# A change to a kernel

A Trainium2 kernel in raw Bass. Each change is traced through the code before it is run; then its result is given, and at the end why.

## The inputs

The reference program's inputs, by name, type and shape:

~~~text
r_bottom_mlp_out: float32 [2048, 128]
ids: int32 [2048, 27]
tbl_0: float32 [1000, 128]
tbl_1: float32 [12500, 128]
tbl_2: float32 [1000, 128]
tbl_3: float32 [1000, 128]
tbl_4: float32 [125000, 128]
tbl_5: float32 [1000, 128]
tbl_6: float32 [1250, 128]
tbl_7: float32 [1250, 128]
tbl_8: float32 [1000, 128]
tbl_9: float32 [1250, 128]
tbl_10: float32 [1000, 128]
tbl_11: float32 [12500, 128]
tbl_12: float32 [1000, 128]
tbl_13: float32 [12500, 128]
tbl_14: float32 [1000, 128]
tbl_15: float32 [1250, 128]
tbl_16: float32 [1250, 128]
tbl_17: float32 [1000, 128]
tbl_18: float32 [1000, 128]
tbl_19: float32 [12500, 128]
tbl_20: float32 [1250, 128]
tbl_21: float32 [1250, 128]
tbl_22: float32 [1250, 128]
tbl_23: float32 [12500, 128]
tbl_24: float32 [1000, 128]
tbl_25: float32 [1250, 128]
tbl_26: float32 [1000, 128]
W_top1: float32 [607, 512]
b_top1: float32 [512]
W_top2: float32 [512, 256]
b_top2: float32 [256]
W_top3: float32 [256, 1]
~~~

## The kernel

This version passes the check below. Parts that the changes do not touch are left out, as marked.

~~~python
import concourse.bass as bass
from concourse import mybir
from contextlib import ExitStack
BATCH, FEATURES, D = 2048, 27, 128
SMALL_VOCAB = 1000
ONEHOT_TABLES = 12
BLOCK, HALF, TILE = 512, 256, 128
BLOCKS, HALVES, TILES = BATCH // BLOCK, BATCH // HALF, BLOCK // TILE
FIRST, LAST, END = 0, BLOCKS - 1, HALVES - 1
PAD = 32
GROUP = 4
J = HALF // GROUP
PG = FEATURES - 1
PAIRS = FEATURES * PG // 2
CHUNK_AT = (0, 120, 231, 351)
CHUNKS = tuple(b - a for a, b in zip(CHUNK_AT, CHUNK_AT[1:]))
CHUNK = max(CHUNKS)
H1, H2 = 512, 256
HIGH, LOW = 0, 1
def is_at(i, h):
    return isinstance(i, int) and i == h
def slots(vocabs):
    onehot = [f for f in range(FEATURES) if vocabs[f] == SMALL_VOCAB][:ONEHOT_TABLES]
    gathered = [f for f in range(FEATURES) if f not in onehot]
    return gathered, onehot
def pair_rows(order):
    rows = []
    for f in range(1, FEATURES):
        for g in range(f):
            a, b = max(order[f], order[g]), min(order[f], order[g])
            rows.append(D + a * (a - 1) // 2 + b)
    return rows
def pair_reads():
    reads = []
    for n in range(PG):
        at = n * (n + 1) // 2
        c = [at < edge for edge in CHUNK_AT[1:]].index(True)
        cuts = (0, 16, n + 1) if n + 1 in (17, 19, 23) else (0, n + 1)
        for a, b in zip(cuts, cuts[1:]):
            reads.append((n, c, at - CHUNK_AT[c] + a, a, b))
    return reads
def dlrm_tower(nc, bottom, ids, ids_onehot, tables, w_bottom_a, w_pairs, w_bottom_b, b1, w2, b2, w3, scratch, out):
    fp32, fp32r, i32 = mybir.dt.float32, mybir.dt.float32r, mybir.dt.int32
    ALU = mybir.AluOpType
    ACT = mybir.ActivationFunctionType
    gathered, onehot = slots([t.shape[0] for t in tables])
    NG, NO = len(gathered), len(onehot)
    VB = 8
    VP = SMALL_VOCAB // VB
    VP_A = VP // 16 * 16
    FQ = 4
    TQ = (NG + FQ - 1) // FQ
    ID_SLOTS = 3
    HOT_SLOTS = 4
    PIECES = 4
    PIECE = BLOCK // PIECES
    PER_SLOT = NO // ID_SLOTS
    assert TQ == 4 and VP <= 128 and NO == 12
    HOTS = NO * VB
    HOTS_INSIDE = HOTS - NO
# ... lines 61 to 68 left out
    BUILDS = len(plan)
    BUILD_BANKS, GRAM_BANKS = 2, 4
    banks = [use[1] % BUILD_BANKS if use[0] == "hot" else
             BUILD_BANKS + use[2] % GRAM_BANKS if use[1] < 3 else (use[2] + NO) % BUILD_BANKS for use in plan]
    def bank_slots(u):
        return range(u * FQ, min((u + 1) * FQ, NG))
    def nth(*use):
        return plan.index(use)
    def used_count(i, a):
        return HOTS_INSIDE * i + a - a // VB + 1
    JT = TILE // GROUP
    DUO = GROUP // 2
    STRIP = DUO * PAD
    GB = JT // 4
    TILE_GRAMS = 2
    GRAMS = TILE_GRAMS * TILES
    GM = STRIP + DUO * FEATURES - 1
    EB = JT // 2
    GR = (GROUP - 1) * PAD + PG
    RB = 4
    RG = (PG + RB - 1) // RB
    M1, M2 = H1 // 128, H2 // 128
    reads = pair_reads()
    READS = len(reads)
    CHUNK_READS = [len([r for r in reads if r[1] == c]) for c in range(3)]
    DENSE = M1 + M2 + 1
    TAIL = RG + 3
    ctx = ExitStack()
    with ctx:
        def sb(name, shape, dt):
            return ctx.enter_context(nc.sbuf_tensor(name, shape, dt))
        def sem(name):
            return ctx.enter_context(nc.semaphore(name))
        def here():
            return (nc.sbuf_base + 31) // 32 * 32
        def over(name, shape, dt, at):
            return nc.alloc_sbuf_tensor_at(name, shape, dt, offset=at)
        WORD = 4
        embT_at = here()
# ... lines 108 to 110 left out
        raw = [over(f"raw{q}", [128, VB * D], fp32, table_at + (2 * q + LOW) * VB * D * WORD) for q in range(NO)]
        hot_at = here()
        hot = sb("hot", [128, HOT_SLOTS, BLOCK], fp32r)
        botT_at = here()
        botT = sb("botT", [128, 2, HALF], fp32r)
        bot = over("bot", [128, HALF], fp32, botT_at + LOW * HALF * WORD)
        pairT_at = here()
        pairT = sb("pairT", [CHUNK, 2, 3, HALF], fp32r)
        pairX = over("pairX", [CHUNK, 3, HALF], fp32, pairT_at + LOW * 3 * HALF * WORD)
        h2 = over("h2", [128, M2, HALF], fp32, pairT_at)
        h1_at = here()
        h1 = sb("h1", [128, M1, HALF], fp32)
        y = over("y", [1, HALF], fp32, h1_at)
        gram_at = here()
        gram = sb("gram", [GM, DUO, PG, JT], fp32)
        gram_end = over("gram_end", [GR, PG, J], fp32, gram_at)
        w1b_more = over("w1b_more", [128, H1], fp32, gram_at)
        w1p_at = here()
        w1p = sb("w1p", [CHUNK, 2, 3, H1], fp32r)
        w1p_raw = over("w1p_raw", [CHUNK, 3, H1], fp32, w1p_at + LOW * 3 * H1 * WORD)
        w1b_at = here()
        w1b = sb("w1b", [128, 2, H1], fp32r)
        w1b_raw = over("w1b_raw", [128, H1], fp32, w1b_at + LOW * H1 * WORD)
        w2s = sb("w2s", [128, M1, H2], fp32)
        w3s = sb("w3s", [128, M2], fp32)
        b1s = sb("b1s", [128, M1], fp32)
# ... lines 137 to 140 left out
        vocab_i = sb("vocab_i", [128, 1], i32)
        vocab = sb("vocab", [128, 1], fp32)
        ident = sb("ident", [128, 128], fp32)
        end_botT = over("end_botT", [128, 2, HALF], fp32r, hot_at)
        end_bot = over("end_bot", [128, HALF], fp32, hot_at + LOW * HALF * WORD)
        KIB = 1024
        packed = over("packed", [J, GROUP, PAIRS], fp32, embT_at)
        end_pairT = over("end_pairT", [CHUNK, 2, 3, HALF], fp32r, embT_at + 6 * KIB)
        end_h1 = over("end_h1", [128, M1, HALF], fp32, embT_at + 12 * KIB)
        end_h2 = over("end_h2", [128, M2, HALF], fp32, embT_at + 16 * KIB)
        end_y = over("end_y", [1, HALF], fp32, embT_at + 18 * KIB)
        ps_build = [ctx.enter_context(nc.psum_tensor(f"ps_build{i}", [128, 512], fp32)) for i in range(BUILD_BANKS)]
        ps_gram = [ctx.enter_context(nc.psum_tensor(f"ps_gram{i}", [128, 1024], fp32)) for i in range(2)]
        ps_dense = [ctx.enter_context(nc.psum_tensor(f"ps_dense{i}", [128, 512], fp32)) for i in range(2)]
        consts_made = sem("consts_made")
        weights_in = sem("weights_in")
# ... lines 157 to 160 left out
        bot_in = sem("bot_in")
        gram_out = sem("gram_out")
        pairs_in = [sem(f"pairs_in{c}") for c in range(3)]
        table_high = sem("table_high")
        table_low = sem("table_low")
        w1b_added = sem("w1b_added")
        weights_high = sem("weights_high")
        weights_low = sem("weights_low")
        loads_begun = sem("loads_begun")
        gathers_begun = sem("gathers_begun")
        gather_sent = sem("gather_sent")
# ... lines 172 to 176 left out
        gram_dve = sem("gram_dve")
        gram_act = sem("gram_act")
        densed = sem("densed")
        bot_high = sem("bot_high")
        bot_low = sem("bot_low")
        pair_high = sem("pair_high")
        pair_low = sem("pair_low")
        h1_made = sem("h1_made")
        dense_act = sem("dense_act")
        end_bot_in = sem("end_bot_in")
        end_bot_high = sem("end_bot_high")
        end_bot_low = sem("end_bot_low")
        end_densed = sem("end_densed")
        end_pair_high = sem("end_pair_high")
        end_pair_low = sem("end_pair_low")
        end_h1_made = sem("end_h1_made")
        end_act = sem("end_act")
        pack_dve = sem("pack_dve")
# ... lines 195 to 198 left out
        WEIGHT_LOADS = 7
        TILE_OUT = 16 * GROUP
        def gram_piece(b):
            src = gram_banks[b][0:GM, 0:GB * DUO * PG].rearrange("p (g c) -> p c g", g=GB)
            return gram.rearrange("p k n j -> p (k n) j")[:, :, b * GB:(b + 1) * GB], src
        def end_piece(t, b):
            src = gram_banks[2 * t + b][0:GR, 0:EB * PG].rearrange("p (g n) -> p n g", n=PG)
            return gram_end[:, :, t * JT + b * EB:t * JT + (b + 1) * EB], src
        gram_banks = [b[:, h * 512:(h + 1) * 512] for b in ps_gram for h in (0, 1)]
        end_ring = gram_banks + ps_build
        def build_at(s):
            return (ps_build + gram_banks)[banks[s]]
        def dense_at(w):
            return ps_dense[w % 2]
        def end_at(w):
            return end_ring[w % len(end_ring)]
        def pack_pieces(u):
            for n in range(u * RB, min((u + 1) * RB, PG)):
                f = n + 1
                at = f * (f - 1) // 2
                src = end_at(u)[0:J, (n % RB) * 128:(n % RB + 1) * 128]
                yield packed[0:J, :, at:at + f], src.rearrange("p (k g) -> p k g", k=GROUP)[:, :, 0:f]
        block = ctx.enter_context(nc.Block())
        @block.sync
        def _(sp):
            def load_idx(s, t0, t1):
                src = ids.rearrange("(t p) f -> p t f", p=TILE)
                sp.dma_start(idx[:, t0:t1, :], src[:, t0:t1, :]).then_inc(idx_in[s], 16)
            def load_ids(n):
                src = ids_onehot[n:n + 1, 0:BLOCK]
                sp.dma_start(id_raw[:, n % ID_SLOTS, :], src.broadcast_to([128, BLOCK])).then_inc(id_in[n % ID_SLOTS], 16)
            def load_id_piece(i, n, p):
                if p == 0:
                    ids_free(i, n)
                src = ids_onehot[n:n + 1, i * BLOCK + p * PIECE:i * BLOCK + (p + 1) * PIECE]
                dst = id_raw[:, n % ID_SLOTS, p * PIECE:(p + 1) * PIECE]
                sp.dma_start(dst, src.broadcast_to([128, PIECE])).then_inc(id_in[n % ID_SLOTS], 16)
            def pace(i, g):
                if g < (TILES - 1) * NG or i < LAST:
                    sp.wait_ge(gather_sent, NG * (TILES * i + 1) + g + 1)
            def load_table(q):
                src = tables[onehot[q]].rearrange("(p v) d -> p (v d)", v=VB)
                sp.dma_start(raw[q][0:VP_A, :], src[0:VP_A, :]).then_inc(raw_in[q], 16)
                sp.dma_start(raw[q][VP_A:VP, :], src[VP_A:VP, :]).then_inc(raw_in[q], 16)
            def ids_free(i, n):
                h, m = (i, n - ID_SLOTS) if n >= ID_SLOTS else (i - 1, [m for m in range(NO) if m % ID_SLOTS == n][-1])
                sp.wait_ge(hot_made, HOTS * h + VB * (m + 1))
                sp.sem_inc(loads_begun, 1)
            def dense_free(h):
                if not is_at(h, 0):
                    sp.wait_ge(densed, DENSE * (h - 1) + M1)
            def load_bottom(h, at):
                dense_free(h)
                sp.sem_inc(loads_begun, 1)
                sp.dma_start(bot[:, :], bottom[:, bass.ds(at, HALF)]).then_inc(bot_in, 16)
            def write_gram(i, t):
                sp.wait_ge(gram_dve, GRAMS * i + TILE_GRAMS * (t + 1))
                sp.wait_ge(gram_act, GRAMS * i + TILE_GRAMS * (t + 1))
                sp.sem_inc(loads_begun, 1)
                for k in range(GROUP):
                    row = k // DUO * STRIP + k % DUO * FEATURES
                    src = gram[row:row + PG, k % DUO, :, :].rearrange("p n j -> p (n j)")
                    sp.dma_start(scratch[t * GROUP + k, :, :, :].rearrange("r n j -> r (n j)"), src).then_inc(gram_out, 16)
            def pairs_written(i, half):
                sp.wait_ge(gram_out, TILE_OUT * (TILES * i + 2 * half + 2))
                sp.sem_inc(loads_begun, 1)
            def read_pairs(half, s):
                src = scratch[half * 2 * GROUP:(half + 1) * 2 * GROUP, :, :, :].rearrange("g r n j -> r g n j")
                n, c, p, a, b = reads[s]
                sp.dma_start(pairX[p:p + b - a, c, :].rearrange("p (g j) -> p g j", j=JT),
                             src[a:b, :, n, :]).then_inc(pairs_in[c], 16)
            def store(h, at, src=y):
                sp.wait_ge(dense_act, (M2 + 1) * (h + 1))
                sp.sem_inc(loads_begun, 1)
                sp.dma_start(out[bass.ds(at, HALF), :].rearrange("b o -> o b"), src[:, :]).then_inc(out_done, 16)
            def one_block(i, at, more=True):
                a, b = 2 * i - 2, 2 * i - 1
                later = [(n, p) for n in range(ID_SLOTS, NO) for p in range(PIECES)]
                load_bottom(a, at - BLOCK)
                pairs_written(i - 1, 0)
                for s in range(READS):
                    pace(i, 7 * s // 8)
                    read_pairs(0, s)
                    load_id_piece(i, *later[s])
                for n, p in later[READS:]:
                    load_id_piece(i, n, p)
                load_bottom(b, at - HALF)
                pairs_written(i - 1, 1)
                for s in range(READS):
                    pace(i, 34 + 4 * s // 7)
                    read_pairs(1, s)
                store(a, at - BLOCK)
                for t in range(TILES if more else 2):
                    write_gram(i, t)
                    if more and t < ID_SLOTS:
                        for p in range(PIECES):
                            load_id_piece(i + 1, t, p)
# ... lines 296 to 331 left out
        def _(pool):
            nc.gpsimd.iota(vocab_i[:, :], pattern=[[1, 1]], base=0, channel_multiplier=VB).then_inc(consts_made, 1)
            nc.gpsimd.memset(ident[:, :], 0.0).then_inc(consts_made, 1)
            pool.wait_ge(consts_made, 2)
            nc.gpsimd.affine_select(out=ident[:, :], in_=ident[:, :], compare_op=ALU.not_equal, fill=1.0, base=0,
                                    pattern=[[-1, 128]], channel_multiplier=1).then_inc(consts_made, 1)
            def gather(i, t):
                for u in range(TQ):
                    h, before = (i, t - 2) if t >= 2 else (i - 1, t + 2)
                    if h >= 0:
                        pool.wait_ge(built, BUILDS * h + nth("rows", before, u) + 1)
                    pool.sem_inc(gathers_begun, 1)
                    for s in bank_slots(u):
                        f = gathered[s]
                        nc.gpsimd.indirect_dma_start(
                            rows[:, t % 2, s * D:(s + 1) * D], None, tables[f],
                            bass.IndirectOffsetOnAxis(idx[:, TILES * i + t, f:f + 1], 0)).then_inc(rows_in[t % 2][u], 16)
                        pool.sem_inc(gather_sent, 1)
            pool.wait_ge(idx_in[0], 16)
            gather(0, 0)
            pool.wait_ge(idx_in[1], 16)
            for t in range(1, TILES):
                gather(0, t)
            for i in range(1, BLOCKS):
                for t in range(TILES):
                    gather(i, t)
        @block.vector
        def _(dve):
            def low_part(dst, whole, high):
                return nc.vector.tensor_tensor(dst, whole, high.bitcast(fp32), ALU.subtract)
            def split_table(q):
                dve.wait_ge(table_high, q + 1)
                low_part(table[0:VP, q, LOW, :], raw[q][0:VP, :], table[0:VP, q, HIGH, :]).then_inc(table_low, 1)
            def make_hot(i, a):
                n, v = a // VB, a % VB
                s = n % ID_SLOTS
                shifted = id_raw[0:VP, s, :].bitcast(fp32)
                if v == 0:
                    use = n // ID_SLOTS + 1
                    dve.wait_ge(id_in[s], 16 * (use if i == FIRST else PER_SLOT + PIECES * (PER_SLOT * (i - 1) + use)))
                    nc.vector.tensor_scalar(shifted, id_raw[0:VP, s, :], vocab[0:VP, 0:1], None,
                                            ALU.subtract).then_inc(id_shifted, 1)
                    dve.wait_ge(id_shifted, NO * i + n + 1)
                if a >= HOT_SLOTS or not is_at(i, FIRST):
                    h, used = (i, a - HOT_SLOTS) if a >= HOT_SLOTS else (i - 1, a - HOT_SLOTS + HOTS)
                    if used % VB == VB - 1:
                        dve.wait_ge(built, BUILDS * h + nth("hot", used // VB) + 1)
                    else:
                        dve.wait_ge(hot_used, used_count(h, used))
                nc.vector.tensor_scalar(hot[0:VP, a % HOT_SLOTS, :], shifted, float(v), None,
                                        ALU.is_equal).then_inc(hot_made, 1)
            def empty_gram(i, t):
                if not (is_at(i, FIRST) and t == 0):
                    dve.wait_ge(gram_out, TILE_OUT * (TILES * i + t))
                for n in range(2):
                    dve.wait_ge(grammed[0], GRAMS * i + TILE_GRAMS * t + n + 1)
                    nc.vector.tensor_copy(*gram_piece(2 * n + 0)).then_inc(gram_dve, 1)
            def empty_end(t):
                if t == 0:
                    dve.wait_ge(gram_out, TILE_OUT * (TILES * LAST + 2))
                dve.wait_ge(grammed[0], GRAMS * LAST + 2 * TILE_GRAMS + t + 1)
                nc.vector.tensor_copy(*end_piece(t, 0)).then_inc(gram_dve, 1)
            def bottom_low(h):
                dve.wait_ge(bot_high, h + 1)
                low_part(botT[:, LOW, :], bot[:, :], botT[:, HIGH, :]).then_inc(bot_low, 1)
            def pairs_low(h):
                for c in range(3):
                    n = CHUNKS[c]
                    dve.wait_ge(pair_high, 3 * h + c + 1)
                    low_part(pairT[0:n, LOW, c, :], pairX[0:n, c, :], pairT[0:n, HIGH, c, :]).then_inc(pair_low, 1)
            def split_weights():
                dve.wait_ge(weights_in, 16 * WEIGHT_LOADS)
                nc.vector.tensor_tensor(w1b_raw[:, :], w1b_raw[:, :], w1b_more[:, :], ALU.add).then_inc(w1b_added, 1)
                dve.wait_ge(weights_high, 1)
                low_part(w1p[:, LOW, :, :], w1p_raw[:, :, :], w1p[:, HIGH, :, :]).then_inc(weights_low, 1)
                dve.wait_ge(weights_high, 2)
                low_part(w1b[:, LOW, :], w1b_raw[:, :], w1b[:, HIGH, :]).then_inc(weights_low, 1)
            def grams(i):
                empty_gram(i, 0)
                if i > FIRST:
                    bottom_low(2 * i - 1)
                    pairs_low(2 * i - 1)
                empty_gram(i, 1)
                make_hot(i + 1, 0)
                make_hot(i + 1, 1)
                empty_gram(i, 2)
                make_hot(i + 1, 2)
                make_hot(i + 1, 3)
                empty_gram(i, 3)
            def hots(i):
                for a in range(HOT_SLOTS, HOTS):
                    make_hot(i, a)
                    if a == VB * 9 - 1:
                        bottom_low(2 * i - 2)
                        pairs_low(2 * i - 2)
            dve.wait_ge(consts_made, 1)
            nc.vector.tensor_copy(vocab[:, :], vocab_i[:, :]).then_inc(dve_step, 1)
            dve.wait_ge(dve_step, 1)
            split_table(0)
            for n in range(NO):
                for v in range(VB):
                    make_hot(FIRST, n * VB + v)
                    if v == 3 and n + 1 < NO:
                        split_table(n + 1)
            split_weights()
            grams(FIRST)
            for i in range(1, LAST):
                hots(i)
                grams(i)
            hots(LAST)
            empty_gram(LAST, 0)
            bottom_low(2 * LAST - 1)
            pairs_low(2 * LAST - 1)
            empty_gram(LAST, 1)
            empty_end(0)
            dve.wait_ge(end_bot_high, 1)
            low_part(end_botT[:, LOW, :], end_bot[:, :], end_botT[:, HIGH, :]).then_inc(end_bot_low, 1)
            empty_end(1)
            for u in range(0, RG, 2):
                dve.wait_ge(end_densed, u + 1)
                for dst, src in pack_pieces(u):
                    last = nc.vector.tensor_copy(dst, src)
                last.then_inc(pack_dve, 1)
            for c in range(3):
                n = CHUNKS[c]
                dve.wait_ge(end_pair_high, c + 1)
                low_part(end_pairT[0:n, LOW, c, :], end_at(RG + c)[0:n, 0:HALF],
                         end_pairT[0:n, HIGH, c, :]).then_inc(end_pair_low, 1)
            bottom_low(END - 1)
            pairs_low(END - 1)
        @block.scalar
        def _(act):
            def load_weights():
                for dst, src in ((w1b_raw[:, :], w_bottom_a), (w1b_more[:, :], w_bottom_b),
                                 (w1p_raw[:, :, :], w_pairs.rearrange("(c p) h -> p c h", c=3)),
                                 (w2s[:, :, :], w2.rearrange("(c p) h -> p c h", p=128)),
                                 (w3s[:, :], w3), (b1s[:, :], b1), (b2s[:, :], b2)):
                    act.dma_start(dst, src).then_inc(weights_in, 16)
            def split_table(q):
                act.wait_ge(raw_in[q], 32)
                nc.scalar.copy(table[0:VP, q, HIGH, :], raw[q][0:VP, :]).then_inc(table_high, 1)
            def split_weights():
                act.wait_ge(weights_in, 16 * WEIGHT_LOADS)
                nc.scalar.copy(w1p[:, HIGH, :, :], w1p_raw[:, :, :]).then_inc(weights_high, 1)
                act.wait_ge(w1b_added, 1)
                nc.scalar.copy(w1b[:, HIGH, :], w1b_raw[:, :]).then_inc(weights_high, 1)
            def emb_hot(i, n):
                s = nth("hot", n)
                act.wait_ge(built, BUILDS * i + s + 1)
                nc.scalar.copy(embT[:, :, NG + n], build_at(s)[:, :]).then_inc(emb_done, 1)
            def emb_rows(i, t, u):
                s = nth("rows", t, u)
                n = len(bank_slots(u))
                act.wait_ge(built, BUILDS * i + s + 1)
                src = build_at(s)[:, 0:n * 128].rearrange("p (f b) -> p b f", f=n)
                nc.scalar.copy(embT[:, t * TILE:(t + 1) * TILE, u * FQ:u * FQ + n], src).then_inc(emb_done, 1)
            def empty_gram(i, t):
                if not (is_at(i, FIRST) and t == 0):
                    act.wait_ge(gram_out, TILE_OUT * (TILES * i + t))
                for n in range(2):
                    act.wait_ge(grammed[1], GRAMS * i + TILE_GRAMS * t + n + 1)
                    nc.scalar.copy(*gram_piece(2 * n + 1)).then_inc(gram_act, 1)
            def empty_end(t):
                if t == 0:
                    act.wait_ge(gram_out, TILE_OUT * (TILES * LAST + 2))
                act.wait_ge(grammed[1], GRAMS * LAST + 2 * TILE_GRAMS + t + 1)
                nc.scalar.copy(*end_piece(t, 1)).then_inc(gram_act, 1)
            def bottom_high(h):
                act.wait_ge(bot_in, 16 * (h + 1))
                nc.scalar.copy(botT[:, HIGH, :], bot[:, :]).then_inc(bot_high, 1)
            def pairs_high(h):
                for c in range(3):
                    n = CHUNKS[c]
                    act.wait_ge(pairs_in[c], 16 * CHUNK_READS[c] * (h + 1))
                    nc.scalar.copy(pairT[0:n, HIGH, c, :], pairX[0:n, c, :]).then_inc(pair_high, 1)
            def layer1(h, m):
                if m == 0 and not is_at(h, 0):
                    act.wait_ge(out_done, 16 * h)
                act.wait_ge(densed, DENSE * h + m + 1)
                nc.scalar.activation(h1[:, m, :], dense_at(m)[:, 0:HALF], ACT.Relu,
                                     bias=b1s[:, m:m + 1]).then_inc(h1_made, 1)
            def layer2(h, m):
                act.wait_ge(densed, DENSE * h + M1 + m + 1)
                nc.scalar.activation(h2[:, m, :], dense_at(M1 + m)[:, 0:HALF], ACT.Relu,
                                     bias=b2s[:, m:m + 1]).then_inc(dense_act, 1)
            def layer3(h):
                act.wait_ge(densed, DENSE * h + DENSE)
                bank = dense_at(M1 + M2)[0:1, 0:HALF]
                nc.scalar.copy(y[:, :].rearrange("p (t j k) -> p t k j", t=2, k=GROUP),
                               bank.rearrange("p (t k j) -> p t k j", t=2, k=GROUP)).then_inc(dense_act, 1)
            def one_block(i, dense):
                for use in order:
                    if use[0] == "hot":
                        emb_hot(i, use[1])
                        if is_at(i, FIRST):
                            if use[1] + 2 < NO:
                                split_table(use[1] + 2)
                            if use[1] == NO - 4:
                                load_weights()
                            if use[1] == NO - 1:
                                split_weights()
                    elif use[0] == "rows":
                        emb_rows(i, use[1], use[2])
                        if dense and use[1:] in ((1, 1), (3, 2)):
                            h = 2 * i - 2 + use[1] // 2
                            bottom_high(h)
                            pairs_high(h)
                    elif use[0] == "gram":
                        if is_at(i, LAST) and use[1] >= 2:
                            empty_end(use[1] - 2)
                        else:
                            empty_gram(i, use[1])
                    elif dense:
                        h = 2 * i - 2 + use[1]
                        if use[0] == "one":
                            layer1(h, 2 * use[2])
                            layer1(h, 2 * use[2] + 1)
                        elif use[0] == "two":
                            for m in range(M2):
                                layer2(h, m)
                        else:
                            layer3(h)
                    if is_at(i, LAST) and use == ("one", 1, 1):
                        act.wait_ge(end_bot_in, 16)
                        nc.scalar.copy(end_botT[:, HIGH, :], end_bot[:, :]).then_inc(end_bot_high, 1)
            split_table(0)
            split_table(1)
            one_block(FIRST, False)
# ... lines 560 to 562 left out
            for u in range(1, RG, 2):
                act.wait_ge(end_densed, u + 1)
                for dst, src in pack_pieces(u):
                    last = nc.scalar.copy(dst, src)
                last.then_inc(pack_act, 1)
            for c in range(3):
                n = CHUNKS[c]
                act.wait_ge(end_densed, RG + c + 1)
                nc.scalar.copy(end_pairT[0:n, HIGH, c, :], end_at(RG + c)[0:n, 0:HALF]).then_inc(end_pair_high, 1)
            bottom_high(END - 1)
            pairs_high(END - 1)
            for m in range(M1):
                act.wait_ge(end_densed, TAIL + m + 1)
                nc.scalar.activation(end_h1[:, m, :], end_at(TAIL + m)[:, 0:HALF], ACT.Relu,
                                     bias=b1s[:, m:m + 1]).then_inc(end_h1_made, 1)
            for m in range(M1):
                layer1(END - 1, m)
            for m in range(M2):
                act.wait_ge(end_densed, TAIL + M1 + m + 1)
                nc.scalar.activation(end_h2[:, m, :], end_at(TAIL + M1 + m)[:, 0:HALF], ACT.Relu,
                                     bias=b2s[:, m:m + 1]).then_inc(end_act, 1)
# ... lines 584 to 590 left out
        def _(pe):
            def build_bank(i, s):
                same = [n for n in range(BUILDS) if banks[n] == banks[s]]
                if s > same[0]:
                    pe.wait_ge(emb_done, BUILDS * i + same[same.index(s) - 1] + 1)
                elif not is_at(i, FIRST):
                    pe.wait_ge(emb_done, BUILDS * (i - 1) + same[-1] + 1)
                    if banks[s] >= BUILD_BANKS:
                        pe.wait_ge(gram_dve, GRAMS * i)
                        pe.wait_ge(gram_act, GRAMS * i)
                return build_at(s)
            def dense_bank(h, w):
                if w < 2:
                    if not is_at(h, 0):
                        pe.wait_ge(dense_act, (M2 + 1) * h - w)
                elif w < 2 + M1:
                    pe.wait_ge(h1_made, M1 * h + w - 1)
                else:
                    pe.wait_ge(dense_act, (M2 + 1) * h + 1)
                return dense_at(w)
            def end_bank(w):
                freed = w - len(end_ring)
                if 0 <= freed < RG:
                    pe.wait_ge(pack_act if freed % 2 else pack_dve, freed // 2 + 1)
                elif RG <= freed < TAIL:
                    pe.wait_ge(end_pair_low, freed - RG + 1)
                elif freed >= TAIL:
                    pe.wait_ge(end_h1_made, freed - TAIL + 1)
                return end_at(w)
            def onehot_unit(i, n):
                bank = build_bank(i, nth("hot", n))
                if is_at(i, FIRST):
                    pe.wait_ge(table_low, n + 1)
                for v in range(VB):
                    a = n * VB + v
                    pe.wait_ge(hot_made, HOTS * i + a + 1)
                    for bits in (HIGH, LOW):
                        last = nc.tensor.matmul(bank[:, :], table[0:VP, n, bits, v * D:(v + 1) * D],
                                                hot[0:VP, a % HOT_SLOTS, :],
                                                start=(v == bits == 0), stop=(v == VB - 1 and bits == LOW))
                    last.then_inc(built if v == VB - 1 else hot_used, 1)
            def transpose_rows(i, t, u):
                bank = build_bank(i, nth("rows", t, u))
                pe.wait_ge(rows_in[t % 2][u], 16 * len(bank_slots(u)) * (2 * i + t // 2 + 1))
                for f, s in enumerate(bank_slots(u)):
                    last = nc.tensor.transpose(bank[:, f * 128:(f + 1) * 128], rows[:, t % 2, s * D:(s + 1) * D], ident[:, :])
                last.then_inc(built, 1)
            def built_before(i, t):
                pe.wait_ge(emb_done, BUILDS * i + (BUILDS if t == 3 else BUILDS - TQ))
# ... lines 640 to 653 left out
            def end_products(t):
                built_before(LAST, t + 2)
                if t == 0:
                    pe.wait_ge(gram_dve, GRAMS * LAST + 2 * TILE_GRAMS)
                    pe.wait_ge(gram_act, GRAMS * LAST + 2 * TILE_GRAMS)
                for b in range(2):
                    for g in range(EB):
                        for k in range(GROUP):
                            x = embT[:, (t + 2) * TILE + (b * EB + g) * GROUP + k, :]
                            last = nc.tensor.matmul(gram_banks[2 * t + b][PAD * k:PAD * k + PG, g * PG:(g + 1) * PG],
                                                    x[:, 0:PG], x[:, 1:FEATURES], start=True, stop=True,
                                                    tile_position=(0, PAD * k))
                    last.then_inc(grammed[b], 1)
            def split_product(bank, w, x, first=False, end=False):
                for m, (a, b) in enumerate(((HIGH, HIGH), (HIGH, LOW), (LOW, HIGH))):
                    last = nc.tensor.matmul(bank, w(a), x(b), start=(first and m == 0), stop=(end and m == 2))
                return last
            def bottom_step(bank, x, m):
                split_product(bank, lambda a: w1b[:, a, m * 128:(m + 1) * 128], lambda b: x[:, b, :], first=True)
            def pairs_step(bank, x, m, c):
                n = CHUNKS[c]
                return split_product(bank, lambda a: w1p[0:n, a, c, m * 128:(m + 1) * 128], lambda b: x[0:n, b, c, :],
                                     end=(c == 2))
            def layer1(h, m):
                bank = dense_bank(h, m)[:, 0:HALF]
                if m == 0:
                    pe.wait_ge(bot_low, h + 1)
                if m == 0 and is_at(h, 0):
                    pe.wait_ge(weights_low, 2)
                bottom_step(bank, botT, m)
                for c in range(3):
                    if m == 0:
                        pe.wait_ge(pair_low, 3 * h + c + 1)
                    last = pairs_step(bank, pairT, m, c)
                last.then_inc(densed, 1)
            def layer2(h, m):
                bank = dense_bank(h, M1 + m)
                for c in range(M1):
                    if m == 0:
                        pe.wait_ge(h1_made, M1 * h + c + 1)
                    last = nc.tensor.matmul(bank[:, 0:HALF], w2s[:, c, m * 128:(m + 1) * 128], h1[:, c, :],
                                            start=(c == 0), stop=(c == M1 - 1))
                last.then_inc(densed, 1)
            def layer3(h):
                bank = dense_bank(h, M1 + M2)
                for c in range(M2):
                    pe.wait_ge(dense_act, (M2 + 1) * h + c + 1)
                    last = nc.tensor.matmul(bank[0:1, 0:HALF], w3s[:, c:c + 1], h2[:, c, :],
                                            start=(c == 0), stop=(c == M2 - 1))
                last.then_inc(densed, 1)
            def relayout():
                pe.wait_ge(gram_dve, GRAMS * LAST + 2 * TILE_GRAMS + 2)
                pe.wait_ge(gram_act, GRAMS * LAST + 2 * TILE_GRAMS + 2)
                for u in range(RG):
                    bank = end_bank(u)
                    for n in range(u * RB, min((u + 1) * RB, PG)):
                        last = nc.tensor.transpose(bank[0:J, (n % RB) * 128:(n % RB) * 128 + GR], gram_end[0:GR, n, :],
                                                   ident[0:GR, 0:GR])
                    last.then_inc(end_densed, 1)
            def pairs_back():
                pe.wait_ge(pack_dve, (RG + 1) // 2)
                pe.wait_ge(pack_act, RG // 2)
                for c in range(3):
                    bank = end_bank(RG + c)
                    for k in range(GROUP):
                        last = nc.tensor.transpose(bank[0:CHUNKS[c], k * J:(k + 1) * J],
                                                   packed[0:J, k, CHUNK_AT[c]:CHUNK_AT[c + 1]], ident[0:J, 0:J])
                    last.then_inc(end_densed, 1)
            def end_layer1():
                pe.wait_ge(end_bot_low, 1)
                for m in range(M1):
                    bottom_step(end_bank(TAIL + m)[:, 0:HALF], end_botT, m)
                for m in range(M1):
                    for c in range(3):
                        if m == 0:
                            pe.wait_ge(end_pair_low, c + 1)
                        last = pairs_step(end_at(TAIL + m)[:, 0:HALF], end_pairT, m, c)
                    last.then_inc(end_densed, 1)
            def end_layer2():
                for m in range(M2):
                    bank = end_bank(TAIL + M1 + m)
                    for c in range(M1):
                        if m == 0:
                            pe.wait_ge(end_h1_made, c + 1)
                        last = nc.tensor.matmul(bank[:, 0:HALF], w2s[:, c, m * 128:(m + 1) * 128], end_h1[:, c, :],
                                                start=(c == 0), stop=(c == M1 - 1))
                    last.then_inc(end_densed, 1)
            def end_layer3():
                bank = end_bank(TAIL + M1 + M2)
                for c in range(M2):
                    pe.wait_ge(end_act, c + 1)
                    last = nc.tensor.matmul(bank[0:1, 0:HALF], w3s[:, c:c + 1], end_h2[:, c, :],
                                            start=(c == 0), stop=(c == M2 - 1))
                last.then_inc(end_densed, 1)
            def one_block(i, dense):
                for use in order:
                    if use[0] == "hot":
                        onehot_unit(i, use[1])
                    elif use[0] == "rows":
                        transpose_rows(i, use[1], use[2])
                    elif use[0] == "gram":
                        if is_at(i, LAST) and use[1] >= 2:
                            end_products(use[1] - 2)
                        else:
                            pair_products(i, use[1])
                    elif dense:
                        h = 2 * i - 2 + use[1]
                        if use[0] == "one":
                            layer1(h, 2 * use[2])
                            layer1(h, 2 * use[2] + 1)
                        elif use[0] == "two":
                            for m in range(M2):
                                layer2(h, m)
                        else:
                            layer3(h)
# ... lines 769 to 787 left out
def kernel(**inputs):
# ... lines 789 to 800 left out
    w_pairs = _np.zeros((3, CHUNK, H1), w1.dtype)
# ... lines 802 to 816 left out
    def operand(name, a):
        a = _np.ascontiguousarray(a)
        arrays[name + "_dram"] = a
        return nc.dram_tensor(name + "_dram", a.shape, _mybir.dt.from_np(a.dtype), kind="ExternalInput").ap()
# ... lines 821 to 823 left out
    args["scratch"] = nc.dram_tensor("gram_dram", (TILES * GROUP, PG, PG, TILE // GROUP), _mybir.dt.float32, kind="Internal").ap()
    args["out"] = nc.dram_tensor("y_dram", (BATCH, 1), _mybir.dt.float32, kind="ExternalOutput").ap()
# ... lines 826 to 829 left out
~~~

## The check

Each version is built for the chip and then run in the instruction-level simulator with its race detector on. The run must end, and the outputs must be finite and agree with the reference within bounds. A version can fail by a data race, a semaphore race, a deadlock, NaN or inf, wrong values, a read of memory that it has not written, or a refusal by the build. The simulator fills memory that was never written with NaN and refuses most reads of bytes that still belong to an earlier tile. The race detector takes semaphore waits and drains, with what follows from them, as order. Queue order serves between TensorE's matmuls and transposes, except in the row-tile case below; on another engine it does not order a compute instruction's write after an earlier compute instruction's read, whatever the distance. It also counts as data races, when nothing orders them, two engines on one PSUM bank and 32-partition quadrant, reads included; two matmuls from different row tiles of one tiling mode into one bank and quadrant; and two Pool instructions in which different Q7 cores both read or both write the same 16 partitions, the cores being counted from each operand's start partition. A wait on an engine's compute instruction covers its earlier compute instructions. Most reads of SBUF or PSUM bytes last written under another tensor's name are refused, padding included.

## Change 1, to the kernel above

~~~diff
--- before.py
+++ after.py
@@ -111,13 +111,9 @@
         raw = [over(f"raw{q}", [128, VB * D], fp32, table_at + (2 * q + LOW) * VB * D * WORD) for q in range(NO)]
         hot_at = here()
         hot = sb("hot", [128, HOT_SLOTS, BLOCK], fp32r)
-        botT_at = here()
-        botT = sb("botT", [128, 2, HALF], fp32r)
-        bot = over("bot", [128, HALF], fp32, botT_at + LOW * HALF * WORD)
-        pairT_at = here()
-        pairT = sb("pairT", [CHUNK, 2, 3, HALF], fp32r)
-        pairX = over("pairX", [CHUNK, 3, HALF], fp32, pairT_at + LOW * 3 * HALF * WORD)
-        h2 = over("h2", [128, M2, HALF], fp32, pairT_at)
+        bot = sb("bot", [128, HALF], fp32)
+        pairT = sb("pairT", [CHUNK, 3, HALF], fp32)
+        h2 = sb("h2", [128, M2, HALF], fp32)
         h1_at = here()
         h1 = sb("h1", [128, M1, HALF], fp32)
         y = over("y", [1, HALF], fp32, h1_at)
@@ -125,12 +121,8 @@
         gram = sb("gram", [GM, DUO, PG, JT], fp32)
         gram_end = over("gram_end", [GR, PG, J], fp32, gram_at)
         w1b_more = over("w1b_more", [128, H1], fp32, gram_at)
-        w1p_at = here()
-        w1p = sb("w1p", [CHUNK, 2, 3, H1], fp32r)
-        w1p_raw = over("w1p_raw", [CHUNK, 3, H1], fp32, w1p_at + LOW * 3 * H1 * WORD)
-        w1b_at = here()
-        w1b = sb("w1b", [128, 2, H1], fp32r)
-        w1b_raw = over("w1b_raw", [128, H1], fp32, w1b_at + LOW * H1 * WORD)
+        w1p = sb("w1p", [CHUNK, 3, H1], fp32)
+        w1b = sb("w1b", [128, H1], fp32)
         w2s = sb("w2s", [128, M1, H2], fp32)
         w3s = sb("w3s", [128, M2], fp32)
         b1s = sb("b1s", [128, M1], fp32)
@@ -141,11 +133,10 @@
         vocab_i = sb("vocab_i", [128, 1], i32)
         vocab = sb("vocab", [128, 1], fp32)
         ident = sb("ident", [128, 128], fp32)
-        end_botT = over("end_botT", [128, 2, HALF], fp32r, hot_at)
-        end_bot = over("end_bot", [128, HALF], fp32, hot_at + LOW * HALF * WORD)
+        end_bot = over("end_bot", [128, HALF], fp32, hot_at)
         KIB = 1024
         packed = over("packed", [J, GROUP, PAIRS], fp32, embT_at)
-        end_pairT = over("end_pairT", [CHUNK, 2, 3, HALF], fp32r, embT_at + 6 * KIB)
+        end_pairT = over("end_pairT", [CHUNK, 3, HALF], fp32, embT_at + 6 * KIB)
         end_h1 = over("end_h1", [128, M1, HALF], fp32, embT_at + 12 * KIB)
         end_h2 = over("end_h2", [128, M2, HALF], fp32, embT_at + 16 * KIB)
         end_y = over("end_y", [1, HALF], fp32, embT_at + 18 * KIB)
@@ -164,8 +155,6 @@
         table_high = sem("table_high")
         table_low = sem("table_low")
         w1b_added = sem("w1b_added")
-        weights_high = sem("weights_high")
-        weights_low = sem("weights_low")
         loads_begun = sem("loads_begun")
         gathers_begun = sem("gathers_begun")
         gather_sent = sem("gather_sent")
@@ -177,18 +166,12 @@
         gram_dve = sem("gram_dve")
         gram_act = sem("gram_act")
         densed = sem("densed")
-        bot_high = sem("bot_high")
-        bot_low = sem("bot_low")
-        pair_high = sem("pair_high")
-        pair_low = sem("pair_low")
         h1_made = sem("h1_made")
         dense_act = sem("dense_act")
         end_bot_in = sem("end_bot_in")
-        end_bot_high = sem("end_bot_high")
-        end_bot_low = sem("end_bot_low")
         end_densed = sem("end_densed")
-        end_pair_high = sem("end_pair_high")
-        end_pair_low = sem("end_pair_low")
+        end_pair_act = sem("end_pair_act")
+        end_pair_dve = sem("end_pair_dve")
         end_h1_made = sem("end_h1_made")
         end_act = sem("end_act")
         pack_dve = sem("pack_dve")
@@ -265,7 +248,7 @@
             def read_pairs(half, s):
                 src = scratch[half * 2 * GROUP:(half + 1) * 2 * GROUP, :, :, :].rearrange("g r n j -> r g n j")
                 n, c, p, a, b = reads[s]
-                sp.dma_start(pairX[p:p + b - a, c, :].rearrange("p (g j) -> p g j", j=JT),
+                sp.dma_start(pairT[p:p + b - a, c, :].rearrange("p (g j) -> p g j", j=JT),
                              src[a:b, :, n, :]).then_inc(pairs_in[c], 16)
             def store(h, at, src=y):
                 sp.wait_ge(dense_act, (M2 + 1) * (h + 1))
@@ -391,26 +374,12 @@
                     dve.wait_ge(gram_out, TILE_OUT * (TILES * LAST + 2))
                 dve.wait_ge(grammed[0], GRAMS * LAST + 2 * TILE_GRAMS + t + 1)
                 nc.vector.tensor_copy(*end_piece(t, 0)).then_inc(gram_dve, 1)
-            def bottom_low(h):
-                dve.wait_ge(bot_high, h + 1)
-                low_part(botT[:, LOW, :], bot[:, :], botT[:, HIGH, :]).then_inc(bot_low, 1)
-            def pairs_low(h):
-                for c in range(3):
-                    n = CHUNKS[c]
-                    dve.wait_ge(pair_high, 3 * h + c + 1)
-                    low_part(pairT[0:n, LOW, c, :], pairX[0:n, c, :], pairT[0:n, HIGH, c, :]).then_inc(pair_low, 1)
-            def split_weights():
+            def add_weights():
                 dve.wait_ge(weights_in, 16 * WEIGHT_LOADS)
-                nc.vector.tensor_tensor(w1b_raw[:, :], w1b_raw[:, :], w1b_more[:, :], ALU.add).then_inc(w1b_added, 1)
-                dve.wait_ge(weights_high, 1)
-                low_part(w1p[:, LOW, :, :], w1p_raw[:, :, :], w1p[:, HIGH, :, :]).then_inc(weights_low, 1)
-                dve.wait_ge(weights_high, 2)
-                low_part(w1b[:, LOW, :], w1b_raw[:, :], w1b[:, HIGH, :]).then_inc(weights_low, 1)
+                nc.vector.tensor_tensor(w1b[:, :], w1b[:, :], w1b_more[:, :], ALU.add).then_inc(w1b_added, 1)
+                dve.wait_ge(w1b_added, 1)
             def grams(i):
                 empty_gram(i, 0)
-                if i > FIRST:
-                    bottom_low(2 * i - 1)
-                    pairs_low(2 * i - 1)
                 empty_gram(i, 1)
                 make_hot(i + 1, 0)
                 make_hot(i + 1, 1)
@@ -421,9 +390,6 @@
             def hots(i):
                 for a in range(HOT_SLOTS, HOTS):
                     make_hot(i, a)
-                    if a == VB * 9 - 1:
-                        bottom_low(2 * i - 2)
-                        pairs_low(2 * i - 2)
             dve.wait_ge(consts_made, 1)
             nc.vector.tensor_copy(vocab[:, :], vocab_i[:, :]).then_inc(dve_step, 1)
             dve.wait_ge(dve_step, 1)
@@ -433,48 +399,35 @@
                     make_hot(FIRST, n * VB + v)
                     if v == 3 and n + 1 < NO:
                         split_table(n + 1)
-            split_weights()
+            add_weights()
             grams(FIRST)
             for i in range(1, LAST):
                 hots(i)
                 grams(i)
             hots(LAST)
             empty_gram(LAST, 0)
-            bottom_low(2 * LAST - 1)
-            pairs_low(2 * LAST - 1)
             empty_gram(LAST, 1)
             empty_end(0)
-            dve.wait_ge(end_bot_high, 1)
-            low_part(end_botT[:, LOW, :], end_bot[:, :], end_botT[:, HIGH, :]).then_inc(end_bot_low, 1)
             empty_end(1)
             for u in range(0, RG, 2):
                 dve.wait_ge(end_densed, u + 1)
                 for dst, src in pack_pieces(u):
                     last = nc.vector.tensor_copy(dst, src)
                 last.then_inc(pack_dve, 1)
-            for c in range(3):
-                n = CHUNKS[c]
-                dve.wait_ge(end_pair_high, c + 1)
-                low_part(end_pairT[0:n, LOW, c, :], end_at(RG + c)[0:n, 0:HALF],
-                         end_pairT[0:n, HIGH, c, :]).then_inc(end_pair_low, 1)
-            bottom_low(END - 1)
-            pairs_low(END - 1)
+            n = CHUNKS[1]
+            dve.wait_ge(end_densed, RG + 2)
+            nc.vector.tensor_copy(end_pairT[0:n, 1, :], end_at(RG + 1)[0:n, 0:HALF]).then_inc(end_pair_dve, 1)
         @block.scalar
         def _(act):
             def load_weights():
-                for dst, src in ((w1b_raw[:, :], w_bottom_a), (w1b_more[:, :], w_bottom_b),
-                                 (w1p_raw[:, :, :], w_pairs.rearrange("(c p) h -> p c h", c=3)),
+                for dst, src in ((w1b[:, :], w_bottom_a), (w1b_more[:, :], w_bottom_b),
+                                 (w1p[:, :, :], w_pairs.rearrange("(c p) h -> p c h", c=3)),
                                  (w2s[:, :, :], w2.rearrange("(c p) h -> p c h", p=128)),
                                  (w3s[:, :], w3), (b1s[:, :], b1), (b2s[:, :], b2)):
                     act.dma_start(dst, src).then_inc(weights_in, 16)
             def split_table(q):
                 act.wait_ge(raw_in[q], 32)
                 nc.scalar.copy(table[0:VP, q, HIGH, :], raw[q][0:VP, :]).then_inc(table_high, 1)
-            def split_weights():
-                act.wait_ge(weights_in, 16 * WEIGHT_LOADS)
-                nc.scalar.copy(w1p[:, HIGH, :, :], w1p_raw[:, :, :]).then_inc(weights_high, 1)
-                act.wait_ge(w1b_added, 1)
-                nc.scalar.copy(w1b[:, HIGH, :], w1b_raw[:, :]).then_inc(weights_high, 1)
             def emb_hot(i, n):
                 s = nth("hot", n)
                 act.wait_ge(built, BUILDS * i + s + 1)
@@ -496,14 +449,6 @@
                     act.wait_ge(gram_out, TILE_OUT * (TILES * LAST + 2))
                 act.wait_ge(grammed[1], GRAMS * LAST + 2 * TILE_GRAMS + t + 1)
                 nc.scalar.copy(*end_piece(t, 1)).then_inc(gram_act, 1)
-            def bottom_high(h):
-                act.wait_ge(bot_in, 16 * (h + 1))
-                nc.scalar.copy(botT[:, HIGH, :], bot[:, :]).then_inc(bot_high, 1)
-            def pairs_high(h):
-                for c in range(3):
-                    n = CHUNKS[c]
-                    act.wait_ge(pairs_in[c], 16 * CHUNK_READS[c] * (h + 1))
-                    nc.scalar.copy(pairT[0:n, HIGH, c, :], pairX[0:n, c, :]).then_inc(pair_high, 1)
             def layer1(h, m):
                 if m == 0 and not is_at(h, 0):
                     act.wait_ge(out_done, 16 * h)
@@ -528,14 +473,8 @@
                                 split_table(use[1] + 2)
                             if use[1] == NO - 4:
                                 load_weights()
-                            if use[1] == NO - 1:
-                                split_weights()
                     elif use[0] == "rows":
                         emb_rows(i, use[1], use[2])
-                        if dense and use[1:] in ((1, 1), (3, 2)):
-                            h = 2 * i - 2 + use[1] // 2
-                            bottom_high(h)
-                            pairs_high(h)
                     elif use[0] == "gram":
                         if is_at(i, LAST) and use[1] >= 2:
                             empty_end(use[1] - 2)
@@ -551,9 +490,6 @@
                                 layer2(h, m)
                         else:
                             layer3(h)
-                    if is_at(i, LAST) and use == ("one", 1, 1):
-                        act.wait_ge(end_bot_in, 16)
-                        nc.scalar.copy(end_botT[:, HIGH, :], end_bot[:, :]).then_inc(end_bot_high, 1)
             split_table(0)
             split_table(1)
             one_block(FIRST, False)
@@ -565,12 +501,10 @@
                 for dst, src in pack_pieces(u):
                     last = nc.scalar.copy(dst, src)
                 last.then_inc(pack_act, 1)
-            for c in range(3):
+            for c in (0, 2):
                 n = CHUNKS[c]
                 act.wait_ge(end_densed, RG + c + 1)
-                nc.scalar.copy(end_pairT[0:n, HIGH, c, :], end_at(RG + c)[0:n, 0:HALF]).then_inc(end_pair_high, 1)
-            bottom_high(END - 1)
-            pairs_high(END - 1)
+                nc.scalar.copy(end_pairT[0:n, c, :], end_at(RG + c)[0:n, 0:HALF]).then_inc(end_pair_act, 1)
             for m in range(M1):
                 act.wait_ge(end_densed, TAIL + m + 1)
                 nc.scalar.activation(end_h1[:, m, :], end_at(TAIL + m)[:, 0:HALF], ACT.Relu,
@@ -608,12 +542,14 @@
                 else:
                     pe.wait_ge(dense_act, (M2 + 1) * h + 1)
                 return dense_at(w)
+            def end_pairs_out(c):
+                pe.wait_ge(end_pair_dve if c == 1 else end_pair_act, c // 2 + 1)
             def end_bank(w):
                 freed = w - len(end_ring)
                 if 0 <= freed < RG:
                     pe.wait_ge(pack_act if freed % 2 else pack_dve, freed // 2 + 1)
                 elif RG <= freed < TAIL:
-                    pe.wait_ge(end_pair_low, freed - RG + 1)
+                    end_pairs_out(freed - RG)
                 elif freed >= TAIL:
                     pe.wait_ge(end_h1_made, freed - TAIL + 1)
                 return end_at(w)
@@ -664,26 +600,22 @@
                                                     x[:, 0:PG], x[:, 1:FEATURES], start=True, stop=True,
                                                     tile_position=(0, PAD * k))
                     last.then_inc(grammed[b], 1)
-            def split_product(bank, w, x, first=False, end=False):
-                for m, (a, b) in enumerate(((HIGH, HIGH), (HIGH, LOW), (LOW, HIGH))):
-                    last = nc.tensor.matmul(bank, w(a), x(b), start=(first and m == 0), stop=(end and m == 2))
-                return last
             def bottom_step(bank, x, m):
-                split_product(bank, lambda a: w1b[:, a, m * 128:(m + 1) * 128], lambda b: x[:, b, :], first=True)
+                nc.tensor.matmul(bank, w1b[:, m * 128:(m + 1) * 128], x[:, :], start=True, stop=False)
             def pairs_step(bank, x, m, c):
                 n = CHUNKS[c]
-                return split_product(bank, lambda a: w1p[0:n, a, c, m * 128:(m + 1) * 128], lambda b: x[0:n, b, c, :],
-                                     end=(c == 2))
+                return nc.tensor.matmul(bank, w1p[0:n, c, m * 128:(m + 1) * 128], x[0:n, c, :],
+                                        start=False, stop=(c == 2))
             def layer1(h, m):
                 bank = dense_bank(h, m)[:, 0:HALF]
                 if m == 0:
-                    pe.wait_ge(bot_low, h + 1)
+                    pe.wait_ge(bot_in, 16 * (h + 1))
                 if m == 0 and is_at(h, 0):
-                    pe.wait_ge(weights_low, 2)
-                bottom_step(bank, botT, m)
+                    pe.wait_ge(w1b_added, 1)
+                bottom_step(bank, bot, m)
                 for c in range(3):
                     if m == 0:
-                        pe.wait_ge(pair_low, 3 * h + c + 1)
+                        pe.wait_ge(pairs_in[c], 16 * CHUNK_READS[c] * (h + 1))
                     last = pairs_step(bank, pairT, m, c)
                 last.then_inc(densed, 1)
             def layer2(h, m):
@@ -720,13 +652,13 @@
                                                    packed[0:J, k, CHUNK_AT[c]:CHUNK_AT[c + 1]], ident[0:J, 0:J])
                     last.then_inc(end_densed, 1)
             def end_layer1():
-                pe.wait_ge(end_bot_low, 1)
+                pe.wait_ge(end_bot_in, 16)
                 for m in range(M1):
-                    bottom_step(end_bank(TAIL + m)[:, 0:HALF], end_botT, m)
+                    bottom_step(end_bank(TAIL + m)[:, 0:HALF], end_bot, m)
                 for m in range(M1):
                     for c in range(3):
                         if m == 0:
-                            pe.wait_ge(end_pair_low, c + 1)
+                            end_pairs_out(c)
                         last = pairs_step(end_at(TAIL + m)[:, 0:HALF], end_pairT, m, c)
                     last.then_inc(end_densed, 1)
             def end_layer2():
~~~

### Trace

1. The diff in order.
 - `botT`/`pairT` lose their split halves. `bot`, `pairT` and `h2` become separate fp32 tensors. `w1p` and `w1b` become plain fp32. `w1b_more` stays over `gram`.
 - `end_bot` moves to `hot_at`. `end_pairT` shrinks to `[CHUNK, 3, HALF]`.
 - The split semaphores go. `end_pair_act` and `end_pair_dve` come.
 - `read_pairs` writes `pairT`.
 - DVE: `bottom_low` and `pairs_low` go, and `split_weights` becomes `add_weights`. At the end one copy, chunk 1, remains.
 - ACT: `split_weights`, `bottom_high`, `pairs_high` and the `end_botT` copy go. At the end chunks 0 and 2 are copied.
 - PE: `end_pairs_out` is new, three products become one fp32 matmul, and the waits become `bot_in`, `w1b_added`, `pairs_in` and `end_bot_in`.

2. Operands of the matmuls. `w1b[:, m*128:(m+1)*128]` is [128,128], `bot` [128,256] and the bank [128,256] fp32, which is 1 KiB of a 2 KiB bank. `pairs_step` takes `w1p[0:n, c, ...]` and `pairT[0:n, c, :]` with n = 120, 111, 120, both from partition 0. The bottom step has `start=True` and the last chunk stops. Each `dense_at(m)` bank holds one group, so the accumulation is sound.

3. Does anything overwrite `bot` or `pairT` while PE still reads them? SP calls `load_bottom(h, ...)`, whose `dense_free(h)` waits `densed >= DENSE*(h-1)+M1`. With M1 = 4 and DENSE = 7, h = 1 waits 4, h = 2 waits 11 and h = 5 waits 32. Each value is the last layer-1 group of half h-1. The `read_pairs` of that half are issued after this wait, so both buffers are free. The same wait puts increments of `bot_in` and `pairs_in` for half h after PE's waits for half h-1. The count `16*CHUNK_READS[c]*(h+1)` is unchanged. `h2` no longer shares bytes with `pairT`.

4. Is every weight in before its reader? DVE waits `16*WEIGHT_LOADS` = 112, adds, and increments `w1b_added`. PE waits `w1b_added` 1 at h = 0. That covers `w1b`, `w1p`, `w2s` and `w3s`, since the increment follows the wait for all seven loads. ACT reads `b1s` only after `densed`, which follows PE's wait. These uses hold.

5. `w1b_more` is the remaining weight buffer: `over("w1b_more", [128, H1], fp32, gram_at)`, bytes 0 to 2047 of each partition of `gram`. Who may write `gram` first, and after what?
 - DVE: `add_weights()` ends in `dve.wait_ge(w1b_added, 1)`, then `grams(FIRST)`. Its own pieces follow the add.
 - ACT: the removed `split_weights` held `act.wait_ge(weights_in, 16 * WEIGHT_LOADS)` and `act.wait_ge(w1b_added, 1)`, run after `emb_hot(0, 11)`. Both went with the hunk. ACT now issues the loads after `emb_hot(0, 8)`, then goes through embedding copies to `empty_gram(0, 0)`.

6. What does `empty_gram(0, 0)` on ACT wait for? The `gram_out` wait is skipped for FIRST and t = 0. It waits `grammed[1] >= 1` and runs `nc.scalar.copy(*gram_piece(1))`. GM = 64 + 54 - 1 = 117, JT = 32 and GB = 8, so the destination is partitions 0 to 116, columns 8 to 15 of each of the 52 rows of 32 fp32. Row 0 gives bytes 32 to 63, row 15 bytes 1952 to 1983. Sixteen rows lie inside the 2048 bytes of `w1b_more`, so the overlap is real.

7. Could `grammed[1]` imply the add through PE? PE reaches the first products through `built_before(0, 0)`, which waits `emb_done >= BUILDS - TQ`. `emb_done` comes from ACT copies, which follow `built`, which follows `table_low` up to 12, `hot_made` up to 96, `rows_in` and the bank waits. DVE emits hot 95 before `add_weights()`, so `hot_made` 96 covers only instructions ahead of the add. PE's only wait on `w1b_added` is in `layer1` at h = 0, and `one_block(FIRST, False)` runs no dense step. Part of `pair_products` is left out; a `gram_dve` wait before its first t = 0 output could not be met by a DVE that is itself waiting for `grammed[0]`, unless it waits for zero. No printed line orders the add.

8. Could another ACT wait close it? ACT's waits up to there are `raw_in`, `built` and `grammed`. Issuing the loads from ACT's own queue does not order their landing: the Trainium skill's DMA page says the completion semaphore gives that order, and ACT waits on none of it here. So ACT's write to `gram` is unordered against both the DMA's write of `w1b_more` and DVE's read of it in `tensor_tensor(w1b, w1b, w1b_more, ALU.add)`. On likely timing the add runs earlier than the transposes and products finish, so the values may come out right; an order is still missing.

9. Another wait that left: `pairs_low(2*i - 1)` sat between `empty_gram(i, 0)` and `empty_gram(i, 1)`, so `gram_dve` for t >= 1 followed the reads of scratch. Now `write_gram(i, 2)` may write scratch rows that `read_pairs(1, s)` of block i-1 still reads, unless PE's dense step of half 2i-1 stands before the products of t = 2. The list `order` is left out, so this stays open. For t = 0 and 1, `store(a)` comes first and its `dense_act` follows `pairs_in` of half a.

10. The end. `end_pairs_out(0)` waits `end_pair_act` 1, `(1)` waits `end_pair_dve` 1 and `(2)` waits `end_pair_act` 2, matching the ACT order 0, 2. With RG = 7 and a ring of 6, chunks use slots 1, 2 and 3, separate banks, with DVE on slot 2 only. `packed` ends at 4*351*4 = 5616 bytes, below 6 KiB, and `end_pairT` spans 6 to 9 KiB. `end_bot` stays within slot 0 of `hot` (bytes 0 to 1023, formerly 1024 to 2047 with the split half below); SP's wait for it is in left-out lines. SBUF use falls.

11. Weighing. The first-met fault is ACT's copy into `gram` with no order after the load and read of `w1b_more`; it holds on every schedule as a missing order. The scratch overwrite in step 9 is possible and later, also a data race. A wrong-name read would need ACT to run ahead of DVE, which the timing makes unlikely. The forecast is a data race on the bytes shared by `gram` and `w1b_more`.

Verdict before the run: it fails with a data race (chance of passing: 6 in 100).

### Result

The version failed with a data race.

~~~text
RaceCondition: Single-core race (core 0)
WRITE(gram) without proper synchronization with prior op READ(w1b_more_63) which is DVE instruction #122, but this WRITE is only synchronized with DVE instructions through #121.
Prior Instruction I-2217 : DVE TensorTensor wait:S[weights_in]>=112 out=[dt.float32@w1b_set:[[512, 128], [1, 512]]] in=[dt.float32@w1b_set:[[512, 128], [1, 512]], dt.float32@w1b_more_63_set:[[512, 128], [1, 512]]] op=AluOpType.add  update:S[w1b_added]++1
Current Instruction I-3081 : ACT TensorCopy wait:S[grammed1]>=1 out=[dt.float32@gram_set+8:[[1664, 117], [32, 52], [1, 8]]] in=[dt.float32@ps_gram0_set+512:[[1024, 117], [1, 52], [52, 8]]]  update:S[gram_act]++1
~~~

## Trying a fix

Steps 5 to 8 found it: ACT's write I-3081 waits only grammed1, covering DVE through #121; the w1b_more read is DVE #122. ACT must wait w1b_added before its first gram write. Step 9's lost scratch order, likely open, gets SP waits on pairs_in before tile 2.

~~~diff
--- before.py
+++ after.py
@@ -273,4 +273,7 @@
                 store(a, at - BLOCK)
                 for t in range(TILES if more else 2):
+                    if t == 2:
+                        for c in range(3):
+                            sp.wait_ge(pairs_in[c], 16 * CHUNK_READS[c] * 2 * i)
                     write_gram(i, t)
                     if more and t < ID_SLOTS:
@@ -442,4 +445,6 @@
                 if not (is_at(i, FIRST) and t == 0):
                     act.wait_ge(gram_out, TILE_OUT * (TILES * i + t))
+                else:
+                    act.wait_ge(w1b_added, 1)
                 for n in range(2):
                     act.wait_ge(grammed[1], GRAMS * i + TILE_GRAMS * t + n + 1)
~~~

The increment of w1b_added follows the wait for all loads and the add, so ACT's first write into gram follows both uses of w1b_more. DVE reaches the add without any gram evacuation, so no cycle arises. SP's new waits count 2 * i halves of reads it has already issued, and later increments follow them. A second fault in left-out lines, such as the load of end_bot, remains the main risk; the printed counts agree, so a pass is likely. Chance of passing: 86 in 100.

The patched version passed the check.

The run confirms that the patched version is ordered in the simulator; it was not run on a chip. The wait on `w1b_added` cures the reported race and gives up some freedom of ACT to run ahead. The waits on `pairs_in` are a guess at the left-out `order`: no run tested them alone or reported a scratch race. They may add order that is not needed, holding SP's write of tile 2 until the reads land.

## Why change 1 failed

The rule behind the message is that a write must be ordered after another engine's earlier read of the same bytes, by semaphore waits or drains and what follows from them. In the passing kernel ACT's `split_weights` supplied it: its wait for the add stood ahead of every ACT write to `gram`.

A chip could be harmed: the skill's overview page says engines run in parallel and unsynchronised access to one memory is a real hazard. A late add would take Gram values as weights; whether timing would bring that about is not run.

The trace in hindsight. The forecast was right. Steps 5 to 8 decided it: the removed ACT wait, the byte overlap, and the chain through `hot_made` 96 that stops just before the add.

Step 7 took PE's path into the first products partly from left-out lines of `pair_products`; the message's "through #121" confirms its conclusion.

Step 9 left open a second race on scratch rows, resting on the unseen `order`. The patched version adds waits there, so its pass does not tell whether that access was already ordered. The pass does settle the unseen `end_bot` load in step 10 for the simulator.

To carry over. When a change deletes an engine's work together with its semaphore waits, check whether a deleted wait also guarded a buffer aliased with one that the engine writes later, here `w1b_more` under `gram`.
